# A change to a kernel

A Trainium2 kernel in raw Bass. Each change is traced through the code before it is run; then its result is given, and at the end why.

## The inputs

The reference program's inputs, by name, type and shape:

~~~text
x: float32 [3125, 128]
src: int32 [100000]
dst: int32 [100000]
edge_attr_32: float32 [100000, 32]
edge_type_8: int32 [100000]
edge_weight: float32 [100000]
L0_gnn_weight: float32 [128, 128]
L0_gnn_bias: float32 [128]
L0_gnn_bn_gamma: float32 [128]
L0_gnn_bn_beta: float32 [128]
L1_gnn_weight: float32 [8, 128, 128]
L2_gnn_att: float32 [8, 32]
L3_gnn_Wq: float32 [128, 128]
L3_gnn_bq: float32 [128]
L3_gnn_Wk: float32 [128, 128]
L3_gnn_bk: float32 [128]
L3_gnn_Wv: float32 [128, 128]
L3_gnn_bv: float32 [128]
L3_gnn_We: float32 [32, 8]
L3_gnn_be: float32 [8]
L3_gnn_Wo: float32 [128, 128]
L3_gnn_bo: float32 [128]
~~~

## The kernel

This version passes the check below. Parts that the changes do not touch are left out, as marked.

~~~python
import concourse.bass as bass
from concourse import mybir
from contextlib import ExitStack
F32 = mybir.dt.float32
BF16 = mybir.dt.bfloat16
I32 = mybir.dt.int32
ALU = mybir.AluOpType
ACT = mybir.ActivationFunctionType
AXX = mybir.AxisListType.X
ENG = mybir.EngineType
P = 128
N = 3125
F = 128
# ... lines 14 to 16 left out
HEADS = 8
HD = F // HEADS
NB = -(-N // P)
NBX = NB + 1
# ... lines 21 to 25 left out
REC = 16
# ... lines 27 to 29 left out
BODY = 16
QUAD = 4
HALF = 8
# ... lines 33 to 51 left out
T_REAL = -(-E // P) + NB - 1
# ... lines 53 to 55 left out
QUADS = SPAN // QUAD
DEEP = 4
HOTS = 6
# ... lines 59 to 61 left out
AHEAD = 3
# ... lines 63 to 80 left out
STAGES = 2
# ... lines 82 to 84 left out
TAIL = NQ_FULL - 8
TABS = 9
FOURS = -(-NB // QUAD)
GAT_PARTS = tuple(slice(QUAD * i, QUAD * i + QUAD) for i in range(FOURS - 2)) + (slice(QUAD * (FOURS - 2), NB),)
GAT_STORES = (slice(0, 12), slice(12, 20), slice(20, NB))
LAST_Q = NQ_FULL - len(GAT_PARTS)
# ... lines 91 to 96 stand in the diff
DENSE_FROM = END_AT + 12
DENSE = tuple(range(DENSE_FROM + DENSE_STEP, LAST_Q - 2, DENSE_STEP))
SIDE = tuple(t - (QUAD if t // QUAD in DENSE else 0) for t in range(32, T_REAL - 24, 60))
DENSE_TILES = tuple(QUAD * q + j for q in DENSE for j in range(QUAD))
DENSE_HOTS, WORK_MASKS = 6, 2
DENSE_PARTS = tuple(range(-(-NB * i // 5), -(-NB * (i + 1) // 5)) for i in range(5))
# ... lines 103 to 109 left out
assert SPAN * 2 * F + QUAD * F + 2 * QUAD * HEADS <= T * REC and SPAN * (F + 1) + AHEAD * HALF + (TURNED + HOTS) * QUAD * F + STAGES * QUAD * (F + 1) <= T * REC and ROUNDS * SPAN == T and RING % 2 == RING % AHEAD == 0
# ... lines 111 to 113 left out
def gnn(nc, a, out):
    ctx = ExitStack()
    with ctx:
        def sb(name, shape, dt=F32):
            return ctx.enter_context(nc.sbuf_tensor(name, shape, dt))
        def sem(name):
            return ctx.enter_context(nc.semaphore(name))
# ... lines 121 to 133 left out
        work = sb("work", [P, T * REC])
        scores = sb("scores", [P, T * HEADS])
        flags = sb("flags", [P, CE + 1], BF16)
        X = sb("X", [P, NB, F])
        nodes = sb("nodes", [P, NBX, F])
        acc = sb("acc", [P, NBX, F + HEADS])
        arena = sb("arena", [P, AHEAD * HALF * P + 5 * T])
        dst_local = sb("dst_local", [P, T + BODY])
# ... lines 142 to 152 left out
        iota = sb("iota", [P, P])
# ... lines 154 to 164 left out
        wqkv = sb("wqkv", [P, 3, F])
        wo = sb("wo", [P, F])
        vecs = sb("vecs", [P, 7, F])
# ... lines 168 to 196 left out
        banks = ctx.enter_context(nc.psum_tensor("banks", [P, 8, QUAD * P], F32))
        psA = banks[:, 0:4, :].rearrange("p b (a c) -> p (b a) c", c=256)
        psT = banks[:, 4:6, :].rearrange("p b (q c) -> p b q c", c=P)
# ... lines 200 to 205 left out
        flat_acc_0 = acc[:, :, :].rearrange("p b f -> p (b f)")
        recs = work[:, 0:EC * REC].rearrange("p (c w) -> p c w", w=REC)
        H = work[:, 0:NB * F].rearrange("p (b f) -> p b f", f=F)
        H2 = work[:, NB * F:2 * NB * F].rearrange("p (b f) -> p b f", f=F)
        zero_rows = work[:, 2 * NB * F:2 * NB * F + max(TM_A - P_CUT * EC // P, TM_B - (E - P_CUT * EC) // P) * MSG]
        sc_t = scores[:, :].rearrange("p (t h) -> p t h", h=HEADS)
        msg_ring = work[:, 0:SPAN * MSG].rearrange("p (s w) -> p s w", w=MSG)
        seq0 = SPAN * MSG + AHEAD * HALF
        msg_seq = work[:, seq0:seq0 + SPAN * MSG].rearrange("p (i s f) -> p i s f", i=RING, f=MSG)
        group_rows = [work[:, c * P * REC:(c + 1) * P * REC] for c in range(TC - 1)] + [
# ... lines 216 to 220 left out
        src_local = work[:, SPAN * MSG:SPAN * MSG + AHEAD * HALF]
        oht0 = SPAN * MSG + AHEAD * HALF
        onehot_tq = work[:, oht0:oht0 + TURNED * QUAD * P].rearrange("p (r q c) -> p r q c", q=QUAD, c=P)
        ohq0 = oht0 + TURNED * QUAD * P
        onehot_q = work[:, ohq0:ohq0 + HOTS * QUAD * P].rearrange("p (r q c) -> p r q c", q=QUAD, c=P)
        stage0 = ohq0 + HOTS * QUAD * P
        stage = work[:, stage0:stage0 + STAGES * QUAD * MSG].rearrange("p (r s w) -> p r s w", r=STAGES, w=MSG)
        quad_bank = [psA[:, 2 * i:2 * i + 2, :].rearrange("p a (b c) -> p (a b) c", c=P) for i in range(4)]
        ps_turn = [psT[:, 0, :, :], psT[:, 1, :, :], quad_bank[0], quad_bank[1]]
        ps_got = [psG[:, 0, :, :], psG[:, 1, :, :], quad_bank[2], quad_bank[3]]
        row_ring = work[:, 0:SPAN * F].rearrange("p (s w) -> p s w", w=F)
        dense0 = SPAN * F
        half = NB * F // 2
        node_parts = [part.bitcast(BF16).rearrange("p (b f) -> p b f", f=F) for part in (
            work[:, dense0:dense0 + half], work[:, dense0 + half:dense0 + 2 * half],
            acc[:, :, :].rearrange("p b f -> p (b f)")[:, 2 * T:2 * T + half])]
        dense0 += 2 * half
        dense_hot = work[:, dense0:dense0 + DENSE_HOTS * QUAD * P // 2].bitcast(BF16)\
            .rearrange("p (r e) -> p r e", e=QUAD * P)
        dense0 += DENSE_HOTS * QUAD * P // 2
        dense_mask = [work[:, dense0 + r * QUAD * P:dense0 + (r + 1) * QUAD * P] for r in range(WORK_MASKS)] + [
            arena[:, r * QUAD * P:(r + 1) * QUAD * P] for r in range(NREL - WORK_MASKS)]
        flat_nodes = nodes[:, :, :].rearrange("p b f -> p (b f)")
        dense_key = flat_nodes[:, 0:2 * QUAD * P].rearrange("p (r e) -> p r e", e=QUAD * P).bitcast(I32)
        dense_src, dense_rel = (flat_nodes[:, i * QUAD * P:(i + 1) * QUAD * P] for i in (2, 3))
        gat_ring = work[:, 0:SPAN * (F + HEADS)].rearrange("p (s w) -> p s w", w=F + HEADS)
        kv_ring = work[:, 0:SPAN * 2 * F].rearrange("p (s w) -> p s w", w=2 * F)
        prod = work[:, SPAN * 2 * F:SPAN * 2 * F + QUAD * F]
        raw0 = SPAN * 2 * F + QUAD * F
        raws = work[:, raw0:raw0 + 2 * QUAD * HEADS].rearrange("p (a w) -> p a w", a=2)
        span_oh = arena[:, 0:SPAN * P].rearrange("p (q j c) -> p q j c", j=QUAD, c=P)
        spare = SPAN * P
        seg_a = arena[:, spare:spare + P]
        seg_b = arena[:, spare + P:spare + 2 * P]
        turned = arena[0:HEADS, spare + 2 * P:spare + 3 * P]
        sc_ring = arena[:, spare + 3 * P:spare + 6 * P].rearrange("p (c w) -> p c w", c=CHUNKS)
        spare += 6 * P
        ends_sel = arena[:, spare:spare + 2 * BODY].rearrange("p (a t) -> p a t", a=2)
        ends_in = arena[0:HEADS, spare + 2 * BODY:spare + 4 * BODY].rearrange("p (a t) -> p a t", a=2)
        carry = arena[0:HEADS, spare + 4 * BODY:spare + 6 * BODY + 1]
        carry_col = arena[:, spare + 6 * BODY + 2:spare + 6 * BODY + 4]
        rescale = arena[0:HEADS, spare + 6 * BODY + 4:spare + 6 * BODY + 7]
# ... lines 263 to 272 left out
        sum_sets = banks[:, 2:8, :].rearrange("p b (a c) -> p (b a) c", c=256)
        quad_bases = maps[:, 0:N_BASES].rearrange("p (c v) -> p c v", v=QUAD + 1)
        scan_in = [onehot[:, 0, 4 * i:4 * i + 4, :] for i in range(2)]
        scan_id = [onehot[:, 1, 4 * i:4 * i + 4, :] for i in range(2)]
        ids_row = [onehot[0:HEADS, 2, :, :].rearrange("p a b -> p (a b)")[:, 0:T],
                   onehot[0:HEADS, 0, :, :].rearrange("p a b -> p (a b)")[:, 0:T]]
        same_row = [onehot[0:HEADS, 1, :, :].rearrange("p a b -> p (a b)")[:, 0:T],
                    flat_acc_0[0:HEADS, T:2 * T]]
        rel_oh = arena[:, N_OH:N_OH + REL_BUFS * QUAD * P].rearrange("p (q j c) -> p q j c", j=QUAD, c=P)
# ... lines 282 to 287 stand in the diff
        src_i = scores[:, EC:2 * EC].bitcast(I32)
        typ_i = scores[:, 2 * EC:3 * EC].bitcast(I32)
        w_in = scores[:, 3 * EC:4 * EC]
        key = scores[:, 4 * EC:5 * EC]
        hit = scores[:, 5 * EC:6 * EC]
        cnt = scores[:, 6 * EC:7 * EC]
# ... lines 294 to 296 left out
        flat_acc = acc[:, :, :].rearrange("p b f -> p (b f)")
# ... lines 298 to 301 left out
        ident = ident_w[:, HEADS:HEADS + P]
        place_i = acc[:, :, :].rearrange("p b f -> p (b f)")[:, 0:EC].bitcast(I32)
        sort_rec = acc[:, :, :].rearrange("p b f -> p (b f)")[:, EC:EC + HALF * REC].rearrange(
            "p (c w) -> p c w", w=REC)
        dst_id = acc[:, :, :].rearrange("p b f -> p (b f)")[:, 0:T]
        map_tmp = onehot[:, :, :, :].rearrange("p a b c -> p (a b c)")[:, 0:T]
        map_tmp2 = onehot[:, :, :, :].rearrange("p a b c -> p (a b c)")[:, T:2 * T]
        map_rhs = acc[:, :, :].rearrange("p b f -> p (b f)")[:, T:2 * T]
        tile_no = acc[:, :, :].rearrange("p b f -> p (b f)")[:, 2 * T:3 * T]
        tile_no_i = tile_no.bitcast(I32)
        place_t = acc[:, :, :].rearrange("p b f -> p (b f)")[:, 3 * T:4 * T].bitcast(I32)
        place_t2 = idx_a[:, 0:T]
        def bc(ap, n):
            return ap.rearrange("p (k o) -> p k o", o=1).to_broadcast([ap.shape[0], ap.shape[1], n])
        def rep(ap, n):
            return ap.rearrange("p (o k) -> p o k", o=1).to_broadcast([ap.shape[0], n, ap.shape[1]])
        def blocks_of(engine, row, first, n, top=NB):
# ... lines 319 to 363 left out
        oh_rdy = sem("oh_rdy")
# ... lines 365 to 376 left out
        acc_used = sem("acc_used")
# ... lines 378 to 403 left out
        ln_sd = sem("ln_sd")
        ln_rs = sem("ln_rs")
        h_blk = sem("h_blk")
        h_rdy = sem("h_rdy")
        h_t = sem("h_t")
        h_t_sb = sem("h_t_sb")
# ... lines 410 to 415 stand in the diff
        bn_mm = sem("bn_mm")
        bn_var = sem("bn_var")
        bn_sd = sem("bn_sd")
        out_done = sem("out_done")
        dense_out = sem("dense_out")
        dense_in = [sem(f"dense_in{i}") for i in range(2)]
# ... lines 422 to 447 left out
        def landed(n, q):
            k = q % QUADS
            rows = [[min(QUAD, T_REAL - QUAD * r) - sum(t // QUAD == r for t in beside_tiles)
                     for r in range(k, NQ_FULL, QUADS)] for beside_tiles in (SIDE + DENSE_TILES, SIDE_ATT, SIDE_ATT)]
            return sent(k) + 16 * (sum(sum(r) for r in rows[:n]) + sum(rows[n][:q // QUADS + 1]))
        at_in = {"1": 0, "2": 1, "3": 2}
        at_beside = {ph: tuple(len(range(k, len(SIDE), 2)) + n * len(range(k, len(SIDE_ATT), 2)) for k in range(2))
                     for n, ph in enumerate(("2", "3"))}
# ... lines 456 to 460 left out
        tab_2 = [k + (i < len(GAT_STORES)) for i, k in enumerate(tab_1)]
        tab_at = {1: tab_1, 2: tab_2, 3: [k + (i < len(KV_PARTS)) for i, k in enumerate(tab_2)]}
        def attr_rounds(engine, start, stop, first, second, steps=range(ATT_STEPS)):
# ... lines 464 to 467 left out
                        second(g, i - 1)
            if stop - start == 1:
                round_(start)
            else:
                with engine.Fori(start, stop) as g:
                    round_(g)
# ... lines 474 to 483 stand in the diff
                engine.wait_ge(h_blk, at_blk[n] + b + 1)
            else:
                engine.wait_ge(h_rdy, at_rdy[n] + 1)
        def wait_if(engine, semaphore, value):
            if not (isinstance(value, int) and value == 0):
                engine.wait_ge(semaphore, value)
# ... lines 490 to 494 left out
        def field_out(copy, engine, s):
# ... lines 496 to 498 left out
            ts = slice(c * P, c * P + k)
            ps = psT[:, s % 2, :, 0:k]
            if w == 0:
                ins = copy(fields[:, 0:4, ts], ps)
            elif w == 1:
                ins = copy(fields[:, 4, ts], ps[:, 0, :])
            else:
                h = 4 * (w - 2)
                ins = copy(sc_t[:, ts, h:h + 4].rearrange("p t h -> p h t"), ps)
# ... lines 508 to 519 left out
        def pout(b):
            return psA[:, 4 * (b % 2):4 * (b % 2) + 4, :].rearrange("p a b -> p (a b)")
        @block.sync
        def _(sp):
            def edge_rows(dst, name, done):
                for rows in (slice(0, EP16), slice(EP16, EP)):
                    sp.dma_start(dst[rows, :], a[name].rearrange("(p c) -> p c", c=EC)[rows, :]).then_inc(done, 16)
# ... lines 527 to 545 left out
            sp.dma_start(rec.rearrange("(p c) w -> p (c w)", c=EC), work[:, 0:EC * REC]).then_inc(rec_out, 16)
# ... lines 547 to 549 left out
            with sp.If(unsorted):
                sp.wait_ge(so_pass, 1)
                sp.dma_start(work[:, 0:EC * REC], rec2.rearrange("(p c) w -> p (c w)", c=EC)).then_inc(so_in, 16)
# ... lines 553 to 556 left out
            def side_store(idx, tiles):
                k = len(tiles)
                with nc.allow_non_contiguous_dma("one index of each partition, for the rows of a tile"):
# ... lines 560 to 569 left out
            def load_turned(n, table, ring):
# ... lines 571 to 573 left out
                rows = ()
                for q in range(NQ_FULL):
# ... lines 576 to 582 left out
                    if 0 <= i < len(SIDE_ATT):
                        if k == 0:
                            sp.wait_ge(beside_out[i % 2], 16 * (at[i % 2] + i // 2))
                        if k % 2 == 0:
                            _, rows = nc.values_load_multi_w_load_instructions(
# ... lines 588 to 590 left out
                        for j in range(SIDE_ROWS):
                            row = SIDE_ROWS * k + j
                            sp.dma_start(beside[row:row + 1, i % 2, 0:width],
                                         table[bass.ds(rows[SIDE_ROWS * (k % 2) + j], 1), :]).then_inc(beside_in[i % 2], 16)
# ... lines 595 to 675 left out
            for b in range(NB):
                sp.wait_ge(h_out, NB + b + 1)
# ... lines 678 to 684 left out
            for i, t in enumerate(SIDE):
                if i >= 2:
                    sp.wait_ge(beside_out[i % 2], 16 * (i // 2))
                for g in range(0, P, BODY):
                    if keys and DENSE[keys[0]] - 2 * DENSE_STEP <= t // QUAD - 2 * QUADS + 2 * g // BODY:
                        load_keys(keys.pop(0))
                    _, rows = nc.values_load_multi_w_load_instructions(
# ... lines 692 to 703 left out
            for i, bs in enumerate(GAT_STORES):
                sp.wait_ge(h_out, 2 * NB + bs.stop)
# ... lines 706 to 709 left out
            for i, k in enumerate(KV_PARTS):
                sp.wait_ge(h_out, 3 * NB + b0 + k)
                sp.dma_start(kv_table[b0 * P:(b0 + k) * P, :].rearrange("(b p) w -> p b w", p=P),
                             kv_stage[:, b0:b0 + k, :]).then_inc(tab_out[i], 16)
# ... lines 714 to 716 left out
            sp.wait_ge(h_out, 4 * NB + half)
            sp.dma_start(out[0:half * P, :].rearrange("(b p) f -> p b f", p=P), X[:, 0:half, :])\
                .then_inc(out_done, 16)
            sp.wait_ge(h_out, 5 * NB)
            sp.dma_start(out[half * P:(NB - 1) * P, :].rearrange("(b p) f -> p b f", p=P), X[:, half:NB - 1, :])\
                .then_inc(out_done, 16)
            sp.dma_start(out[(NB - 1) * P:N, :], X[0:NLAST, NB - 1, :]).then_inc(out_done, 16)
            sp.wait_ge(out_done, 48)
        @block.gpsimd
        def _(pool):
# ... lines 727 to 729 left out
            nc.gpsimd.iota(iota_i[:], pattern=[[1, P]], base=0, channel_multiplier=0).then_inc(iota_set, 1)
            nc.gpsimd.iota(node_no_i[:], pattern=[[1, 1]], base=0, channel_multiplier=1).then_inc(iota_set, 1)
            nc.gpsimd.iota(tile_no_i, pattern=[[1, T]], base=0, channel_multiplier=0).then_inc(iota_set, 1)
# ... lines 733 to 738 left out
            nc.gpsimd.affine_select(out=head_mask[:], in_=head_mask[:], compare_op=ALU.is_ge, fill=0.0, base=0,
                                    pattern=[[-HD, HEADS]], channel_multiplier=1).then_inc(iota_set, 1)
# ... lines 741 to 747 left out
            pool.wait_ge(h_t, NB)
# ... lines 749 to 816 left out
            for n, table, ring in ((2, gat_table, gat_ring), (3, kv_table, kv_ring)):
                if n == 3:
                    pool.wait_ge(acc_used, 1)
                    nc.gpsimd.memset(acc[:, :, :], 0.0).then_inc(added, 2 * HALF)
# ... lines 821 to 831 left out
        def _(act):
# ... lines 833 to 835 left out
            for rows in (slice(0, NLAST16), slice(NLAST16, NLAST)):
                act.dma_start(X[rows, NB - 1, :], a["x"][(NB - 1) * P:N, :][rows, :]).then_inc(x_in, 16)
# ... lines 838 to 861 left out
            def std(n):
                act.wait_ge(ln_var, at_ln[n - 1] + 1)
                nc.scalar.activation(col[:, 4, :], col[:, 3, :], ACT.Sqrt).then_inc(ln_sd, 1)
            def part_rows(n, i, bs, to):
                act.wait_ge(ln_var, at_ln[n] + i + 1)
                nc.scalar.activation(col[:, 4, bs], col[:, 3, bs], ACT.Sqrt).then_inc(ln_sd, 1)
                act.wait_ge(ln_rs, at_ln[n] + i + 1)
                return [lambda b=b: nc.scalar.activation(to(b), X[:, b, :], ACT.Relu, bias=col[:, 6, b:b + 1],
                                                         scale=col[:, 5, b:b + 1]).then_inc(h_blk, 1)
                        for b in range(bs.start, bs.stop)]
            def norm(n, b):
                if b in early:
                    if b == 0:
                        act.wait_ge(ln_rs, at_ln[n] + 1)
                    nc.scalar.activation(H[:, b, :], X[:, b, :], ACT.Relu, bias=col[:, 6, b:b + 1],
                                         scale=col[:, 5, b:b + 1]).then_inc(h_blk, 1)
            def transpose_out(n, b):
                act.wait_ge(h_t, n * NB + b + 1)
                nc.scalar.activation(hT[:, b % 2, :], psT[:, b % 2, 0, :], ACT.Copy).then_inc(h_t_sb, 1)
            def soft_out(n, ex):
# ... lines 882 to 889 left out
                def together(q):
                    act.wait_ge(apart_rdy, (n - 1) * NQ_FULL + q + 1)
                    nc.scalar.activation(span_oh[:, q % QUADS, :, :], span_oh[:, q % QUADS, :, :], ACT.Relu,
                                         bias=ones[:, 0:1], scale=-1.0).then_inc(oh_rdy, 1)
# ... lines 894 to 929 left out
            for b in range(NB):
                if b + 1 < NB:
                    transpose_out(0, b + 1)
                act.wait_ge(h_mm, b + 1)
                nc.scalar.activation(nodes[:, b, :], pout(b)[:, 0:F], ACT.Copy).then_inc(h_out, 1)
# ... lines 935 to 953 left out
            for q in range(NQ_FULL):
# ... lines 955 to 958 left out
                nc.scalar.activation(onehot_tq[:, q % TURNED, :, :], ps_turn[q % DEEP], ACT.Copy).then_inc(oht_rdy, 1)
# ... lines 960 to 970 left out
            part_starts = [p.start for p in REL_PARTS]
            held = {"rows": []}
            def norm_next():
                if not held["rows"] and part_starts:
                    i = len(REL_PARTS) - len(part_starts)
                    part_starts.pop(0)
                    held["rows"] = part_rows(1, i, REL_PARTS[i], lambda b: nodes[:, b, :])
                if held["rows"]:
                    held["rows"].pop(0)()
# ... lines 980 to 982 left out
            for b in range(NB):
                new_part = b + 1 in [p.start for p in REL_PARTS]
                if b + 2 not in [p.start for p in REL_PARTS]:
# ... lines 986 to 990 left out
                act.wait_ge(h_mm, NB + b + 1)
                if b >= TABS:
                    act.wait_ge(tab_out[b % TABS], 16 * (b // TABS + tab_late[b % TABS]))
                nc.scalar.activation(rel_stage[:, b % TABS, 0:REL_ACT], pout(b)[:, 0:REL_ACT], ACT.Copy)\
# ... lines 995 to 997 left out
            def apart(q):
                if q >= REL_BUFS:
                    act.wait_ge(agg, at_agg["1"] + QUAD * (q - REL_BUFS + 1))
                for t in range(QUAD * q, QUAD * q + QUAD):
                    ins = nc.scalar.activation(rel_oh[:, q % REL_BUFS, t % QUAD, :], iota[:, :], ACT.Abs,
                                               bias=dst_local[:, t:t + 1], scale=-1.0)
                ins.then_inc(apart_rdy, 1)
            def together(q):
                act.wait_ge(apart_rdy, q + 1)
                nc.scalar.activation(rel_oh[:, q % REL_BUFS, :, :], rel_oh[:, q % REL_BUFS, :, :], ACT.Relu,
                                     bias=ones[:, 0:1], scale=-1.0).then_inc(oh_rdy, 1)
            def copy_ids(m):
                act.wait_ge(ids_turned, m + 1)
                nc.scalar.activation(scan_id[m % 2], spare_bank.rearrange("p (j c) -> p j c", c=P), ACT.Copy).then_inc(ids_copied, 1)
# ... lines 1012 to 1018 left out
            def four_out(i):
                b, k = QUAD * i, min(QUAD, NB - QUAD * i)
                act.wait_ge(h_t, 2 * NB + b + k)
                if i >= 2:
                    act.wait_ge(h_mm, 2 * NB + QUAD * (i - 1))
                nc.scalar.activation(h4T[:, i % 2, 0:k, :], banks[:, i, :].rearrange("p (q c) -> p q c", c=P)[:, 0:k, :],
                                     ACT.Copy).then_inc(h_t_sb, k)
            for i, bs in enumerate(GAT_PARTS):
                for row in part_rows(2, i, bs, lambda b: acc[:, b, 0:F]):
                    row()
                if 0 < i < len(GAT_PARTS) - 1:
                    four_out(i - 1)
                if i == len(GAT_PARTS) - 2:
                    four_out(i)
# ... lines 1033 to 1044 stand in the diff
        @block.tensor
        def _(pe):
            def node_products(n, weights):
                def wait_block(b):
                    if n < 4:
                        wait_rows(pe, n, b)
                    elif b == 0:
                        pe.wait_ge(h_rdy, at_rdy[n] + 1)
                rows = nodes if n == 1 else H
                wait_block(0)
                nc.tensor.transpose(psT[:, 0, 0, :], rows[:, 0, :], ident).then_inc(h_t, 1)
                part_starts = [p.start for p in REL_PARTS] if n == 1 else []
                def turn_next(b):
                    wait_block(b + 1)
                    nc.tensor.transpose(psT[:, (b + 1) % 2, 0, :], rows[:, b + 1, :], ident).then_inc(h_t, 1)
                for b in range(NB):
                    if b + 1 < NB and b + 1 not in part_starts:
                        turn_next(b)
                    pe.wait_ge(h_t_sb, n * NB + b + 1)
                    if b >= 2:
                        pe.wait_ge(h_out, n * NB + b - 1)
                        if n == 1:
                            pe.wait_ge(h_out_act, b - 1)
                    if n == 4 and b + 2 == nodes_part(1).start:
                        pe.wait_ge(h_rdy, at_rdy[n] + 2)
                    at = 0
                    for w in weights:
                        width = w.shape[1] * (w.shape[2] if len(w.shape) > 2 else 1)
                        ins = nc.tensor.matmul(pout(b)[:, at:at + width], hT[:, b % 2, :], w, start=True, stop=True)
                        at += width
                    ins.then_inc(h_mm, 1)
                    if b + 1 in part_starts:
                        turn_next(b)
            def turn_four(i):
                b, k = QUAD * i, min(QUAD, NB - QUAD * i)
                wait_rows(pe, 2, b + k - 1)
                for j in range(k):
                    ins = nc.tensor.transpose(banks[:, i, j * P:(j + 1) * P], acc[:, b + j, 0:F], ident)
                ins.then_inc(h_t, k)
            def head_products(i):
                b, k = QUAD * i, min(QUAD, NB - QUAD * i)
                pe.wait_ge(h_t_sb, 2 * NB + b + k)
                for j in range(k):
                    ins = nc.tensor.matmul(banks[:, i, 16 * j:16 * (j + 1)], h4T[:, i % 2, j, :],
                                           att_blk[:], start=True, stop=True)
                ins.then_inc(h_mm, k)
            def soft_pass(n, rows, width, sum_rows):
                ph = f"{n}"
                def fetch(q, blocks):
# ... lines 1094 to 1096 left out
                    for j in range(QUAD):
                        ins = nc.tensor.matmul(psG[:, q % 2, j, 0:width], oht_ring[r][:, j * P:(j + 1) * P], rows(blocks[j]),
# ... lines 1099 to 1105 left out
                def sum_quad(q, places):
# ... lines 1107 to 1109 left out
                    pe.wait_ge(oh_rdy, at_oh[ph] + q + 1)
# ... lines 1111 to 1117 left out
                def turn_scores(i, q):
                    pe.wait_ge(quad_rdy, at_quad[ph] + min(q, NQ_FULL))
                    pe.wait_ge(diff_rdy, at_chunk[ph] + i - 1)
                    nc.tensor.transpose(turn_bank[:, 0:P], sc_ring[:, (i - 1) % CHUNKS, :], ident).then_inc(sc_turned, 1)
# ... lines 1122 to 1133 left out
                def turn_shifts(i):
                    pe.wait_ge(diff_rdy, at_chunk[ph] + i)
                    nc.tensor.transpose(link_bank[:, 64:64 + P], seg_a, ident).then_inc(diff_turned, 1)
# ... lines 1137 to 1225 left out
            for s, (c, w) in enumerate(turns):
# ... lines 1227 to 1231 left out
                rows = group_rows[c].rearrange("p (e w) -> p e w", w=REC)
# ... lines 1233 to 1237 left out
            pe.wait_ge(h_out, NB)
            def turn(q):
                pe.wait_ge(oh_rdy, q + 1)
# ... lines 1241 to 1266 left out
            for h in range(TM // HALF):
# ... lines 1268 to 1270 left out
                pe.wait_ge(oh_rdy, at_oh["0b"] + h + 1)
# ... lines 1272 to 1290 left out
            node_products(1, [w_rel[:, 0:4, :], w_rel[:, 4:8, :]])
            def turn_ids(m):
                pe.wait_ge(ids_wide, m + 1)
                pe.wait_ge(ids_copied, m)
                for j in range(min(QUAD, BODIES - QUAD * m)):
                    ins = nc.tensor.transpose(spare_bank[:, j * P:(j + 1) * P], scan_in[m % 2][:, j, :], ident)
                ins.then_inc(ids_turned, 1)
            def spread_ends(i):
                row, half = (0, 0, P - 1, P - 1, 0)[i], slice((i % 2) * (T // 2), (i % 2 + 1) * (T // 2))
                pe.wait_ge(ids_copied, SETS)
                pe.wait_ge(ends_copied, i)
                what = dst_id[:, half] if i < 4 else dst_local[:, 0:T:BODY]
                nc.tensor.matmul(spare_bank[0:HEADS, 0:what.shape[1]], ident[:, row:row + 1].to_broadcast([P, HEADS]), what,
                                 start=True, stop=True).then_inc(tile_ends, 1)
            def dense_part(k, s):
# ... lines 1306 to 1311 left out
                for b in DENSE_PARTS[s] if s < len(DENSE_PARTS) else ():
                    n = k * NB + b
                    pe.wait_ge(hot_rdy, n + 1)
                    for i, part in enumerate(node_parts):
# ... lines 1316 to 1318 left out
                for r in DENSE_REL.get(s, ()):
                    if r == 0:
                        pe.wait_ge(mask_rdy, (k + 1) * NREL)
                        nc.tensor.matmul(spare_bank, nil[:, 0:P], rep(nil[:, 0:P], QUAD), start=True, stop=False)
# ... lines 1323 to 1326 left out
                    if r == NREL - 1:
                        ins = nc.tensor.matmul(spare_bank, nil[:, 0:P], rep(nil[:, 0:P], QUAD), start=False, stop=True)
                    ins.then_inc(mask_used, 1)
            pe.wait_ge(h_out, 2 * NB)
            pe.wait_ge(h_out_act, NB)
            zero_blocks(True)
            for q in range(NQ_FULL):
# ... lines 1334 to 1339 left out
                pe.wait_ge(oh_rdy, at_oh["1"] + q + 1)
                if q in DENSE:
                    pe.wait_ge(dense_set, DENSE.index(q) + 1)
                else:
                    pe.wait_ge(quad_dma[q % QUADS], landed(0, q))
                for i, t in enumerate(SIDE):
# ... lines 1346 to 1359 left out
                        head_products(i - 3)
            turn_four(4)
            head_products(3)
            head_products(4)
            turn_four(5)
            turn_four(6)
# ... lines 1366 to 1372 stand in the diff
        def _(dve):
            V = nc.vector
            def drain():
                dve.drain()
            def row_stats(b0, b1):
                for b in range(b0, b1):
                    V.bn_stats(stats[:, b, :], X[:, b, :])
            def row_vars(bs):
                drain()
                V.tensor_tensor(col[:, 0, bs], stats[:, bs, 1], stats[:, bs, 4], ALU.add)
                V.tensor_tensor(col[:, 1, bs], stats[:, bs, 1], stats[:, bs, 4], ALU.subtract)
                V.tensor_tensor(col[:, 2, bs], stats[:, bs, 2], stats[:, bs, 5], ALU.add)
                drain()
                V.tensor_tensor(col[:, 3, bs], col[:, 1, bs], col[:, 1, bs], ALU.mult)
                V.tensor_scalar(col[:, 7, bs], col[:, 0, bs], 0.5, None, ALU.mult)
                drain()
                V.scalar_tensor_tensor(col[:, 2, bs], col[:, 3, bs], F / 4.0, col[:, 2, bs], ALU.mult, ALU.add)
                drain()
                V.tensor_scalar(col[:, 3, bs], col[:, 2, bs], 1.0 / F, LN_EPS, ALU.mult, ALU.add).then_inc(ln_var, 1)
            def row_scales(count, bs):
                dve.wait_ge(ln_sd, count)
                V.reciprocal(col[:, 5, bs], col[:, 4, bs])
                drain()
                V.scalar_tensor_tensor(col[:, 6, bs], col[:, 7, bs], -1.0, col[:, 5, bs], ALU.mult, ALU.mult)\
                    .then_inc(ln_rs, 1)
            def layernorm(n):
                row_stats(0, NB)
                row_vars(slice(0, NB))
                V.tensor_tensor(H[:, late, :], X[:, late, :], bc(col[:, 7, late], F), ALU.subtract)
                row_scales(at_ln[n - 1] + 1, slice(0, NB))
                V.scalar_tensor_tensor(H[:, late, :], H[:, late, :], 0.0, bc(col[:, 5, late], F), ALU.max, ALU.mult)\
                    .then_inc(h_rdy, 1)
            def block_out(n, b, put):
                dve.wait_ge(h_mm, n * NB + b + 1)
                put(b, pout(b)).then_inc(h_out, 1)
            def soft_pass(n, f0, weights, score):
                ph, d0 = f"{n}", (F if f0 == 0 else 0)
                def segments(ch):
# ... lines 1411 to 1416 left out
                    V.tensor_tensor(ends_sel, rep(tile_sel[:], 2), bc(seg_b[:, ::P - 1], BODY), ALU.mult)\
                        .then_inc(ends_rdy, 1)
                def carries(ch):
# ... lines 1420 to 1429 left out
                    for d in range(2):
                        ins = V.tensor_tensor(carry_exp[:, d, :].rearrange("p (t h) -> p t h", h=HEADS),
                                              rep(ident[0:HEADS, 0:HEADS], BODY),
                                              bc(carry[:, d * (BODY + 1):d * (BODY + 1) + BODY], HEADS), ALU.mult)
# ... lines 1434 to 1461 left out
                def scale_first(ch, block):
# ... lines 1463 to 1465 left out
                    rows = acc[:, bass.ds(block, 1), f0:f0 + F].rearrange("p o (h d) -> p (o h) d", d=HD)
                    V.tensor_tensor(rows, rows, bc(by, HD), ALU.mult).then_inc(scaled, 1)
                    den = acc[:, bass.ds(block, 1), d0:d0 + HEADS]
                    V.tensor_tensor(den, den, by.rearrange("p (o h) -> p o h", o=1), ALU.mult).then_inc(scaled, 1)
# ... lines 1470 to 1475 left out
                def weigh(i, k, q):
                    if 0 <= q - 8 < NQ_FULL:
                        dve.wait_ge(ex_rdy, at_chunk[ph] + i - 1)
                        rows, ex = weights(QUAD * ((q - 8) % QUADS))
# ... lines 1480 to 1482 left out
                        rows = rows.rearrange("p s (h d) -> p s h d", d=HD)
                        V.tensor_tensor(rows, rows, ex.rearrange("p s (h o) -> p s h o", o=1)
                                        .to_broadcast([P, QUAD, HEADS, HD]), ALU.mult).then_inc(wgt_rdy, 1)
# ... lines 1486 to 1512 left out
            def shares(eps_op, f0):
                den, d0 = H2[:, :, 0:HEADS], (F if f0 == 0 else 0)
                V.tensor_scalar(den, acc[:, 0:NB, d0:d0 + HEADS], 1e-10, None, eps_op)
                drain()
                V.reciprocal(den, den)
                drain()
                for i in range(2):
                    bs = nodes_part(i)
                    k = bs.stop - bs.start
                    ins = V.tensor_tensor(H[:, bs, :].rearrange("p b (h d) -> p b h d", d=HD),
                                          acc[:, bs, f0:f0 + F].rearrange("p b (h d) -> p b h d", d=HD),
                                          den[:, bs, :].rearrange("p b (h o) -> p b h o", o=1)
                                          .to_broadcast([P, k, HEADS, HD]), ALU.mult)
                    if f0:
                        ins.then_inc(h_rdy, 1)
                if not f0:
                    ins.then_inc(acc_used, 1)
# ... lines 1530 to 1559 left out
            V.tensor_tensor(X[:, :, :], X[:, :, :], H, ALU.add).then_inc(work_free, 1)
# ... lines 1561 to 1704 left out
            for m in range(3):
# ... lines 1706 to 1723 left out
                if m == 2:
                    ps = psA[:, 0:2, :].rearrange("p a b -> p (a b)")
                    V.tensor_copy(maps[96:P, B_COL:B_COL + TM_B + HALF], ps[96:P, 0:TM_B + HALF])
                    V.tensor_scalar(src_lo_b, ps[:, 0:TM_B], float(P), None, ALU.mult)
                    drain()
                    continue
                for c in range(2):
                    ps = psA[:, 4 * m + 2 * c:4 * m + 2 * c + 2, :].rearrange("p a b -> p (a b)")[:, 0:T // 2]
                    cs = slice(c * (T // 2), (c + 1) * (T // 2))
                    V.tensor_copy(maps[32 * m:32 * m + 32, cs], ps[32 * m:32 * m + 32, :])
                    V.tensor_scalar((src_lo if m else block_lo)[:, cs], ps, float(P), None, ALU.mult)
                    if m == 0:
                        V.tensor_scalar(map_tmp2[:, c * NH:(c + 1) * NH], ps[:, ::QUAD], float(NBX - QUAD), None, ALU.min)
# ... lines 1737 to 1739 left out
                for c in range(2):
                    ps = psA[64:96, 2 * c:2 * c + 2, :].rearrange("p a b -> p (a b)")[:, 0:T // 2]
                    V.tensor_tensor(maps[64:96, c * (T // 2):(c + 1) * (T // 2)].rearrange("p (q j) -> p q j", j=QUAD),
                                    ps.rearrange("p (q j) -> p q j", j=QUAD),
                                    bc(map_tmp2[64:96, c * NH:(c + 1) * NH], QUAD), ALU.subtract)
# ... lines 1745 to 1756 left out
            V.tensor_tensor(dst_local[:, 0:T], fields[:, 0, :], block_lo[:], ALU.subtract)
# ... lines 1758 to 1762 left out
            V.tensor_scalar(map_tmp, dst_local[:, 0:T], float(P), None, ALU.is_lt)
            V.tensor_scalar(map_tmp2, dst_local[:, 0:T], 0.0, None, ALU.is_ge)
# ... lines 1765 to 1776 left out
            V.tensor_tensor(fields[:, 0, :], fields[:, 0, :], tile_no, ALU.subtract)
            drain()
            V.tensor_tensor(fields[:, 0, :], fields[:, 0, :], map_tmp, ALU.mult)
            drain()
            V.tensor_tensor(idx_a[:, 0:T], fields[:, 0, :], tile_no, ALU.add).then_inc(tiles_set, 1)
            def hot_deep(i):
# ... lines 1783 to 1790 stand in the diff
            for i, q in enumerate(ORDER):
                if i + HOTS - 1 < NQ_FULL:
                    hot_deep(i + HOTS - 1)
                dve.wait_ge(got, i + 1)
                if q < NQ_A:
                    to, made = msg_ring[:, QUAD * (q % QUADS):QUAD * (q % QUADS) + QUAD, :], quad_rdy
                    if q >= QUADS:
                        dve.wait_ge(quad_dma[q % QUADS], sent(q % QUADS, q // QUADS))
                        for n, t in enumerate(SIDE_L0):
                            if t // QUAD == q - QUADS:
                                dve.wait_ge(apart_in[n % 2], 16 * (n // 2 + 1))
                else:
                    j = q - NQ_A
                    to, made = stage[:, j % STAGES, :, :], stage_rdy
                    if j >= STAGES:
                        dve.wait_ge(stage_out[j % STAGES], 16 * (j // STAGES))
                V.tensor_tensor(to[:, :, 0:F], ps_got[i % DEEP],
                                bc(weight[:, QUAD * q:QUAD * q + QUAD], F), ALU.mult)
                V.tensor_copy(to[:, :, F], src_f[:, QUAD * q:QUAD * q + QUAD]).then_inc(made, 1)
# ... lines 1810 to 1812 left out
            V.tensor_copy(iota_ps, iota[:, :])
            drain()
            def prepare(h):
# ... lines 1816 to 1823 left out
                V.tensor_tensor(onehot[:, b, :, :], rep(iota_ps, HALF), bc(local, P), ALU.is_equal).then_inc(oh_rdy, 1)
            dve.wait_ge(oh_rdy, at_oh["0b"])
# ... lines 1826 to 1833 left out
            for i in range(2):
                bs = nodes_part(i)
                dve.wait_ge(sums_done, i + 1)
                V.tensor_tensor(H[:, bs, :], block_sums[:, bs, :], rep(vecs[:, 0, :], bs.stop - bs.start), ALU.add)\
# ... lines 1838 to 1842 left out
            fold(H, bn[:, 1, :])
# ... lines 1844 to 1846 left out
            for i in range(2):
                bs = nodes_part(i)
                V.tensor_tensor(H[:, bs, :], H[:, bs, :], rep(bn[:, 0, :], bs.stop - bs.start), ALU.subtract)\
# ... lines 1850 to 1855 left out
            V.reciprocal(bn[:, 3, :], bn[:, 2, :])
            drain()
            V.tensor_tensor(bn[:, 3, :], bn[:, 3, :], vecs[:, 1, :], ALU.mult)
            drain()
            def rel_out(b, ps):
                if b >= TABS:
                    dve.wait_ge(tab_out[b % TABS], 16 * (b // TABS + tab_late[b % TABS]))
                return V.tensor_copy(rel_stage[:, b % TABS, REL_ACT:1024], ps[:, REL_ACT:1024])
            made = 0
            for i, bs in enumerate(REL_PARTS):
                n = bs.stop - bs.start
                mid = bs.start + n // 2
# ... lines 1868 to 1897 left out
            def widen(m):
                k = min(QUAD, BODIES - QUAD * m)
                V.tensor_copy(scan_in[m % 2][:, 0:k, :].rearrange("p a (t h) -> p (a t) h", h=HEADS),
                              bc(dst_id[:, QUAD * BODY * m:BODY * (QUAD * m + k)], HEADS)).then_inc(ids_wide, 1)
# ... lines 1902 to 1931 left out
            V.tensor_reduce(tile_sel[:], ident.rearrange("p (t h) -> p t h", h=HEADS), AXX, ALU.add)
            V.tensor_reduce(head_sel[:], ident.rearrange("p (t h) -> p h t", h=HEADS), AXX, ALU.add)
# ... lines 1934 to 1940 left out
            V.tensor_tensor(sc_t, sc_t, rep(be[:], T), ALU.add)
            def dense_quad(k):
# ... lines 1943 to 1951 left out
                for b in range(NB):
# ... lines 1953 to 1955 left out
                    V.tensor_scalar(dense_hot[:, n % DENSE_HOTS, :], dense_src, thr[:, b:b + 1], node_no[:, 0:1],
                                    ALU.subtract, ALU.is_equal).then_inc(hot_rdy, 1)
                dve.wait_ge(hot_used, (k + 1) * NB)
                for r in range(NREL):
                    V.scalar_tensor_tensor(dense_mask[r], dense_rel, float(r), spare_bank,
                                           ALU.is_equal, ALU.mult).then_inc(mask_rdy, 1)
# ... lines 1962 to 1967 left out
            for i, part in enumerate(node_parts):
                for b in range(0, NB, 5):
                    V.tensor_copy(part[:, b:b + 5, :], nodes[:, b:b + 5, :])
                    drain()
                    if i < 2:
                        V.tensor_tensor(nodes[:, b:b + 5, :], nodes[:, b:b + 5, :], part[:, b:b + 5, :], ALU.subtract)
                drain()
            V.memset(nodes[:, 0, 0:1], 0.0).then_inc(parts_set, 1)
            for k in range(len(DENSE)):
                dense_quad(k)
            def heads_out(i):
                b, k = QUAD * i, min(QUAD, NB - QUAD * i)
                dve.wait_ge(h_mm, 2 * NB + b + k)
                ps = banks[:, i, 0:16 * k].rearrange("p (j w) -> p j w", w=16)
                V.tensor_copy(acc[:, b:b + k, F:F + HEADS], ps[:, :, 0:HEADS])
                V.tensor_copy(s_dst[:, b:b + k, :], ps[:, :, HEADS:2 * HEADS]).then_inc(h_out, k)
            for i, bs in enumerate(GAT_PARTS):
                dve.wait_ge(sums_done, 2 + i + 1)
                V.tensor_tensor(X[:, bs, :], X[:, bs, :], block_sums[:, bs, :], ALU.add)
                drain()
                row_stats(bs.start, bs.stop)
                row_vars(bs)
                row_scales(at_ln[2] + i + 1, bs)
                if i >= 3:
                    heads_out(i - 3)
            for i in range(len(GAT_PARTS) - 3, FOURS):
# ... lines 1994 to 1996 left out
            V.memset(acc[:, :, :], 0.0).then_inc(added, 2 * HALF)
            def gat_score(q, to):
                r = q % QUADS
                raw = raws[:, q % 2, :].rearrange("p (s h) -> p s h", h=HEADS)
                V.tensor_tensor(raw, psG[:, q % 2, :, 0:HEADS], gat_ring[:, QUAD * r:QUAD * r + QUAD, F:F + HEADS], ALU.add)\
                    .then_inc(sum_rdy, 1)
                dve.wait_ge(sum_rdy, q + 1)
# ... lines 2004 to 2020 stand in the diff
                V.tensor_tensor(prod.rearrange("p (s w) -> p s w", w=F), psG[:, q % 2, :, :],
                                kv_ring[:, QUAD * r:QUAD * r + QUAD, 0:F], ALU.mult).then_inc(prod_rdy, 1)
                dve.wait_ge(prod_rdy, q + 1)
                V.tensor_reduce(raw, prod.rearrange("p (s d) -> p s d", d=HD), AXX, ALU.add).then_inc(sum_rdy, 1)
                dve.wait_ge(sum_rdy, NQ_FULL + q + 1)
                V.scalar_tensor_tensor(to, raw, float(HD) ** -0.5, scores[:, QUAD * HEADS * q:QUAD * HEADS * (q + 1)],
                                       ALU.mult, ALU.add).then_inc(quad_rdy, 1)
            soft_pass(3, HEADS, lambda s: (kv_ring[:, s:s + QUAD, F:2 * F], kv_ring[:, s:s + QUAD, F - HEADS:F]), kv_score)
            shares(ALU.add, HEADS)
            for b in range(NB):
                block_out(4, b, lambda b, ps: V.tensor_tensor(X[:, b, :], X[:, b, :], ps[:, 0:F], ALU.add))
# ... lines 2032 to 2048 left out
~~~

## The check

Each version is built for the chip and then run in the instruction-level simulator with its race detector on. The run must end, and the outputs must be finite and agree with the reference within bounds. A version can fail by a data race, a semaphore race, a deadlock, NaN or inf, wrong values, a read of memory that it has not written, or a refusal by the build. The simulator fills memory that was never written with NaN and refuses most reads of bytes that still belong to an earlier tile.

## Change 1, to the kernel above

~~~diff
--- before.py
+++ after.py
@@ -91,6 +91,7 @@
 REL_PARTS = (slice(0, 5), slice(5, 13), slice(13, NB))
 REL_ACT = 512
 KV_PARTS = (7, 7, 6, 4, 1)
+NORM_PARTS = (slice(0, 4), slice(4, 11), slice(11, NB))
 SET_AT = 4
 END_AT = SET_AT + SETS + 2
 DENSE_STEP = 9
@@ -282,6 +283,8 @@
         spare_bank = banks[:, 7, :]
         beside = bn[:, :, :].rearrange("p (s a) f -> p s (a f)", s=2)
         rel_stage = work[:, NB * F:NB * F + TABS * NREL * F].rearrange("p (r w) -> p r w", r=TABS)
+        rows_t = work[:, NB * F:2 * NB * F].rearrange("p (b f) -> p b f", f=F)
+        scan_den = work[:, 4 * NB * F:4 * NB * F + NB * HEADS].rearrange("p (b h) -> p b h", h=HEADS)
         kv_stage = work[:, 2 * NB * F:4 * NB * F].rearrange("p (b w) -> p b w", w=2 * F)
         h4T = work[:, 2 * NB * F:2 * NB * F + 2 * QUAD * P].rearrange("p (r q c) -> p r q c", r=2, c=P)
         dst_i = scores[:, 0:EC].bitcast(I32)
@@ -410,6 +413,8 @@
         h_mm = sem("h_mm")
         h_out = sem("h_out")
         h_out_act = sem("h_out_act")
+        q_mm = sem("q_mm")
+        q_out = sem("q_out")
         tab_out = [sem(f"tab_out{i}") for i in range(TABS)]
         msgs_done = sem("msgs_done")
         bn_in = sem("bn_in")
@@ -474,10 +479,10 @@
         def nodes_part(i):
             return slice(0, NB // 2) if i == 0 else slice(NB // 2, NB)
         early, late = range(NB // 2), slice(NB // 2, NB)
-        rows_by_act = [NB // 2, NB, NB, NB // 2]
+        rows_by_act = [NB // 2, NB, NB, NB]
         at_blk = [sum(rows_by_act[:n]) for n in range(4)]
         at_rdy = [sum(k < NB for k in rows_by_act[:n]) for n in range(5)]
-        ln_parts = [1, len(REL_PARTS), len(GAT_PARTS), 1]
+        ln_parts = [1, len(REL_PARTS), len(GAT_PARTS), len(NORM_PARTS)]
         at_ln = [sum(ln_parts[:n]) for n in range(4)]
         def wait_rows(engine, n, b):
             if b < rows_by_act[n]:
@@ -1033,12 +1038,19 @@
             for i in range(FOURS - 2, FOURS):
                 four_out(i)
             soft_out(2, lambda c: gat_ring[:, BODY * c:BODY * (c + 1), F:F + HEADS])
-            std(4)
-            norm(3, 0)
-            norm(3, 1)
+            rows = part_rows(3, 0, NORM_PARTS[0], lambda b: H[:, b, :])
+            starts = [p.start for p in NORM_PARTS]
             for b in range(NB):
-                norm(3, b + 2)
-                transpose_out(3, b)
+                if rows:
+                    rows.pop(0)()
+                if rows and b == 0:
+                    rows.pop(0)()
+                if b + 1 in starts:
+                    i = starts.index(b + 1)
+                    rows = part_rows(3, i, NORM_PARTS[i], lambda b: H[:, b, :])
+                    rows.pop(0)()
+                act.wait_ge(h_t, 3 * NB + b + 1)
+                nc.scalar.activation(rows_t[:, b, :], psT[:, b % 2, 0, :], ACT.Copy).then_inc(h_t_sb, 1)
             soft_out(3, lambda c: kv_ring[:, BODY * c:BODY * (c + 1), F - HEADS:F])
             for b in range(NB):
                 transpose_out(4, b)
@@ -1366,7 +1378,26 @@
             head_products(5)
             head_products(6)
             soft_pass(2, lambda r: s_dst[:, bass.ds(r, 1), :], HEADS, lambda s: gat_ring[:, s, :])
-            node_products(3, [wqkv[:, :, :]])
+            wait_rows(pe, 3, 0)
+            nc.tensor.transpose(psT[:, 0, 0, :], H[:, 0, :], ident).then_inc(h_t, 1)
+            for b in range(NB):
+                if b + 1 < NB:
+                    wait_rows(pe, 3, b + 1)
+                    nc.tensor.transpose(psT[:, (b + 1) % 2, 0, :], H[:, b + 1, :], ident).then_inc(h_t, 1)
+                pe.wait_ge(h_t_sb, 3 * NB + b + 1)
+                if b >= 2:
+                    pe.wait_ge(h_out, 3 * NB + b - 1)
+                nc.tensor.matmul(pout(b)[:, 0:2 * F], rows_t[:, b, :], wqkv[:, 1:3, :], start=True, stop=True)\
+                    .then_inc(h_mm, 1)
+            pe.wait_ge(h_out, 4 * NB)
+            for i in range(FOURS):
+                if i >= 4:
+                    pe.wait_ge(q_out, i - 3)
+                for b in range(QUAD * i, min(QUAD * (i + 1), NB)):
+                    ins = nc.tensor.matmul(banks[:, i % 4, P * (b % QUAD):P * (b % QUAD + 1)], rows_t[:, b, :],
+                                           wqkv[:, 0, :], start=True, stop=True)
+                ins.then_inc(q_mm, 1)
+            pe.wait_ge(q_out, FOURS)
             soft_pass(3, lambda r: nodes[:, bass.ds(r, 1), :], F, lambda s: kv_ring[:, s, F - HEADS:2 * F])
             node_products(4, [wo[:]])
         @block.vector
@@ -1783,8 +1814,10 @@
                 q = ORDER[i]
                 if i >= HOTS:
                     dve.wait_ge(tr_done, i - HOTS + 1)
-                V.tensor_tensor(onehot_q[:, i % HOTS, :, :], rep(iota[:, :], QUAD),
-                                bc(dst_local[:, QUAD * q:QUAD * q + QUAD], P), ALU.is_equal).then_inc(oh_rdy, 1)
+                for j in range(QUAD):
+                    ins = V.tensor_scalar(onehot_q[:, i % HOTS, j, :], iota[:, :],
+                                          dst_local[:, QUAD * q + j:QUAD * q + j + 1], None, ALU.is_equal)
+                ins.then_inc(oh_rdy, 1)
             dve.wait_ge(group_t, 2 * TC + 4)
             for i in range(HOTS - 1):
                 hot_deep(i)
@@ -2004,17 +2037,52 @@
                 V.scalar_tensor_tensor(to, raws[:, q % 2, :], 0.2, raws[:, q % 2, :], ALU.mult, ALU.max)\
                     .then_inc(quad_rdy, 1)
             soft_pass(2, 0, lambda s: (gat_ring[:, s:s + QUAD, 0:F], gat_ring[:, s:s + QUAD, F:F + HEADS]), gat_score)
-            shares(ALU.max, 0)
-            drain()
-            V.tensor_tensor(X[:, :, :], X[:, :, :], H, ALU.add)
-            drain()
-            layernorm(4)
-            def kv_out(b, ps):
-                V.tensor_tensor(nodes[:, b, :], ps[:, 0:F], vecs[:, 3, :], ALU.add)
-                return V.tensor_tensor(kv_stage[:, b, :], ps[:, F:3 * F],
-                                       vecs[:, 4:6, :].rearrange("p a f -> p (a f)"), ALU.add)
-            for b in range(NB):
-                block_out(3, b, kv_out)
+            den = scan_den[:, :, :]
+            V.tensor_scalar(den, acc[:, 0:NB, F:F + HEADS], 1e-10, None, ALU.max)
+            drain()
+            V.reciprocal(den, den)
+            drain()
+            def kv_out(b):
+                block_out(3, b, lambda b, ps: V.tensor_tensor(
+                    kv_stage[:, b, :], ps[:, 0:2 * F], vecs[:, 4:6, :].rearrange("p a f -> p (a f)"), ALU.add))
+            made = 0
+            for i, bs in enumerate(NORM_PARTS):
+                k, mid = bs.stop - bs.start, (bs.start + bs.stop) // 2
+                ins = V.tensor_tensor(H[:, bs, :].rearrange("p b (h d) -> p b h d", d=HD),
+                                      acc[:, bs, 0:F].rearrange("p b (h d) -> p b h d", d=HD),
+                                      den[:, bs, :].rearrange("p b (h o) -> p b h o", o=1)
+                                      .to_broadcast([P, k, HEADS, HD]), ALU.mult)
+                if i == len(NORM_PARTS) - 1:
+                    ins.then_inc(acc_used, 1)
+                if i == 2:
+                    kv_out(made)
+                    made += 1
+                drain()
+                V.tensor_tensor(X[:, bs, :], X[:, bs, :], H[:, bs, :], ALU.add)
+                if i == 2:
+                    kv_out(made)
+                    made += 1
+                drain()
+                row_stats(bs.start, mid)
+                if i:
+                    kv_out(made)
+                    made += 1
+                row_stats(mid, bs.stop)
+                if i == 2:
+                    kv_out(made)
+                    made += 1
+                row_vars(bs)
+                if i:
+                    kv_out(made)
+                    made += 1
+                row_scales(at_ln[3] + i + 1, bs)
+            for b in range(made, NB):
+                kv_out(b)
+            for i in range(FOURS):
+                b, k = QUAD * i, min(QUAD, NB - QUAD * i)
+                dve.wait_ge(q_mm, i + 1)
+                V.tensor_tensor(nodes[:, b:b + k, :], banks[:, i % 4, 0:k * P].rearrange("p (q c) -> p q c", c=P),
+                                rep(vecs[:, 3, :], k), ALU.add).then_inc(q_out, 1)
             V.tensor_tensor(X[:, :, :], X[:, :, :], rep(vecs[:, 6, :], NB), ALU.add)
             def kv_score(q, to):
                 r, raw = q % QUADS, raws[:, q % 2, :]
~~~

### Trace

1. The hunks in order.
- `NORM_PARTS` adds three row slices: 0..3, 4..10 and 11..24.
- `rows_t` is a view of `work` columns 3200..6399, and `scan_den` a view of 12800..12999.
- `q_mm` and `q_out` are new semaphores.
- `rows_by_act[3]` becomes 25 and `ln_parts[3]` becomes 3.
- The Activation part makes all rows of phase 3, and copies transposes to `rows_t[:, b, :]` instead of `hT`.
- The PE part forms K and V first, then Q from `rows_t` into banks 0..3.
- `hot_deep` builds each one-hot with four `tensor_scalar` instructions.
- The Vector part splits the norm into parts, interleaves `kv_out`, and writes `nodes` from the Q banks.

2. Counts. `at_blk` is [0, 12, 37, 62]. Phase 3 waits on `h_blk` 63..87, and Activation adds 25. `at_rdy` is [0, 1, 1, 1, 1]. Phase 4 waits for `h_rdy` 2 and 3; one increment comes from the remaining layernorm and two from `shares(ALU.add, HEADS)`. `GAT_PARTS` has six entries, so `at_ln` is [0, 1, 4, 10]. The three parts wait for 11, 12 and 13 on `ln_var`, `ln_sd` and `ln_rs`, and each part adds one to each. The removed `layernorm(4)` takes its `h_rdy` with it, and the lowered base agrees.

3. Activation trips. At b=0 rows 0 and 1 are made, at b=1 row 2, at b=2 row 3. At b=3 the list is empty, 4 is in `starts`, and part 1 begins with row 4. At b=10 part 2 begins with row 11; b=23 makes row 24. PE trip b needs row b+1, which is always made before the copy of block b.

4. Can the interleaving deadlock? During part 1 Vector calls `kv_out(0)` and `kv_out(1)`, which need rows 0..2, all of part 0. During part 2 it calls 2..6. Block 3 needs row 4 for the preceding transpose, and part 1's `row_scales` is already done. Block 6 needs row 7. Vector then waits for `ln_sd` 13. Activation reaches that Sqrt at b=10 after the transpose of block 9, issued in PE trip 8. PE trip 7 needs `h_out` 3*NB+6, and seven increments exist by then. The chain moves.

5. PSUM in the K/V loop. `pout(b)[:, 0:2 * F]` is 256 columns in bank 0 or 2; reuse waits for `h_out` 3*NB+b-1, which is block b-2. Transposes use banks 4 and 5, and overwriting block b-1's bank follows trip b-1's `h_t_sb` wait. For Q, `pe.wait_ge(h_out, 4 * NB)` frees banks 0..3. At i=4 bank 0 waits for `q_out` 1; at i=6 bank 2 waits for 3. Each product is closed, so repeated `start=True` in a bank destroys no partial sum. `pe.wait_ge(q_out, FOURS)` makes all seven groups of `nodes` ready before soft pass 3.

6. The Vector rewrite. `scan_den` is written by `V.tensor_scalar(den, ...)`, then drained, inverted and drained before use. It ends at 13000; the size `T * REC` rests on left-out constants. `rel_stage` stays below it, ending at 3200+9*NREL*128, and `gat_ring` and `kv_ring` start at column 0. Is each `H` to `X` dependency drained? Yes: `drain()` stands between the multiply and the add, and again before `row_stats`. `acc_used` rides on the third multiply, the last read of `acc`, and both earlier multiplies are followed by drains. The operands of `kv_out` are one PSUM input and one SBUF input, which is legal.

7. `hot_deep`. The pointer scalar is a [P, 1] slice of `dst_local`, made long before and followed by printed drains. The four writes fill slots j=0..3 of one ring entry, and the last carries one `oh_rdy`. The Trainium skill describes VectorE as a strict FIFO. The count stays one per quad.

8. Who overwrites the bytes of `rows_t`? `rows_t` is `work[:, 3200:6400]`. `kv_ring` is `work[:, 0:SPAN * 2 * F]`. `q - 8` in `weigh` beside `q % QUADS` points to QUADS=8 and SPAN=32, so the ring is columns 0..8191 with 256 per slot. Slots 12..24 then cover all of `rows_t`; slot 13 covers columns 3328..3583, which are `rows_t` blocks 1 and 2. The first ring fill, quads 3 to 6, writes these bytes by DMA.

9. When are these bytes last read? Formerly the transposed rows went to `hT`, and `H` was finished with before the last `h_out`. Now PE reads `rows_t[:, b, :]` a second time, after `pe.wait_ge(h_out, 4 * NB)`, for b=0..24. That same last `h_out` also releases sync: `sp.wait_ge(h_out, 3 * NB + b0 + k)` with b0+k=25, then the final store and its `tab_out`. So the store of the table and the Q products start from the same event, on unordered queues.

10. Does anything order the gather after Q? A gather of `kv_table` naturally needs the stores' `tab_out`, and `kv_ring` overlaying `kv_stage` needs it too. Neither carries word of Q. The semaphores that do are new, so all their uses are in the diff: `q_mm` is awaited only by Vector, `q_out` only by PE. Neither sync nor pool awaits them. Pool's printed wait in phase 3, `acc_used`, is met in the norm's third part, before K and V are finished. After Q, the `X` addition increments nothing. Pool lines 821 to 831 and sync's 571 to 573 and 576 to 582 are left out; but they are unchanged, and a first-round wait there would have to be on something soft pass 3 itself signals after `q_out`. No printed line shows such a wait.

11. Is the overlap also real in time? PE has 25 fp32 products to issue, with three `q_out` waits among them, while the last store has one block. The Trainium skill puts a DMA's fixed cost near 2 µs, so the first gathers can land while Q runs. Values may survive, since low blocks are read early, yet the accesses stay unordered. Slot 24 covers block 23 and block 24, the last ones read.

12. Weighing. Semaphore counts, banks, drains and the progress chain hold. The one open fault is the PE read of `rows_t` for Q against the DMA fill of `kv_ring` slots 12..24, write after read, with no printed edge between them. The remaining doubt is a hidden wait in the gather code. The forecast is a data race reported in SBUF `work` at the start of phase 3.

Verdict before the run: it fails with a data race (chance of passing: 21 in 100).

### Result

The version failed with a data race.

~~~text
RaceCondition: Single-core race (core 0)
WRITE(work) without proper synchronization with prior op READ(work) which is PE instruction #8806, but this WRITE is only synchronized with PE instructions through #8805. The current op is SDMA packets on SWDGE queue 0 (qPoolDynamic) engines 0,1,2,3,4,5,6,7,8,9,10,11,12,13,14,15 (#2382 on engine 0).
Prior Instruction I-106118 :  PE Matmult wait:S[h_out]>=100 out=[dt.float32@banks_set:[[4096, 128], [1, 128]]] in=[dt.float32@wqkv_set:[[384, 128], [1, 128]], dt.float32@work_set+3200:[[13056, 128], [1, 128]]] start_tensor_calc=True stop_tensor_calc=True tile_size=(128, 128) tile_position=(0, 0) 
Current Instruction I-49784 :  PL DMACopy out=[dt.float32@work_set+3072:[[13056, 128], [1, 256]]] in=[dt.float32@kv_table_set:[[256, 3200], [1, 256]], dt.int32@idx_a_set+12:[[832, 128], [1, 1]], R[Pool_last_index_49782]] queue=qPoolDynamic mode=Copy oob_is_err=True cce_op=AluOpType.bypass single_packet=False ant_dge_precooked=False  update:S[quad_dma3]+=16
~~~

## Trying a fix

Steps 8 to 10 found this fault. The write at `work_set+3072` is `kv_ring` slot 12, columns 3072 to 3327; PE #8806, waiting for `h_out` 100, reads `rows_t` block 0 at 3200. Pool must await all seven `q_mm` increments before gathering.

~~~diff
--- before.py
+++ after.py
@@ -824,4 +824,5 @@
                     pool.wait_ge(acc_used, 1)
                     nc.gpsimd.memset(acc[:, :, :], 0.0).then_inc(added, 2 * HALF)
+                    pool.wait_ge(q_mm, FOURS)
                 for i in range(TABS):
                     pool.wait_ge(tab_out[i], 16 * tab_at[n][i])
~~~

`q_mm` rises once on the last product of each group, so `FOURS`, seven, covers every read of `rows_t`. The products need no phase 3 gather, and the memset is issued before the new wait, so no cycle arises. No space is added. The remaining risk is a first-round ring write issued by sync in left-out lines, or another race that this one hid. `SIDE` starts at tile 32, which makes an early side row unlikely if `SIDE_ATT` does likewise. Chance of passing: 83 in 100.

The patched version passed the check.

The run confirms that holding Pool until `q_mm` reaches `FOURS` removes the reported race and that no further failure follows; the patched version was not run on a chip. The patch cures the fault and keeps the whole change. It gives up some overlap: the slots below 12 and above 24 hold none of `rows_t`, yet their gathers wait too. A wait just before the gather of quad 3 would spare slots 0 to 11, likely in left-out lines.

## Why change 1 failed

The deciding rule, that a DMA write must be ordered after an engine's read of the same bytes, comes from the message. Before the change `node_products` read `hT` in one product per block, closed by `h_mm` and `h_out`, so the table store's release already covered every read. The skill overview calls unsynchronised access a real hazard, so a chip could compute Q from K/V rows. Not run there; block 0, read first, may survive.

The trace in hindsight. The forecast before the first run was right, for the right cause. Steps 8 to 10 decided it, and they hold except for the ring size in step 8; the patched version, which adds only a Pool wait on `q_mm`, bears them out.

Step 8 inferred QUADS=8, SPAN=32 and a ring of columns 0..8191 from `q - 8`, and that is false. The message gives `work` rows of 13056 elements, so `T * REC` makes T 816, and the printed assert `ROUNDS * SPAN == T` cannot hold with SPAN=32 and a whole number of rounds. The three P-wide chunks of `sc_ring`, with BODY=16 slots each, point to SPAN=48 and QUADS=12, so to a ring of columns 0..12287. Slots 12 to 24, and with them quads 3 to 6, cover `rows_t` all the same, because a slot's place depends on its width of 256 alone. Step 10 rested on left-out gather lines, and the message settles that no hidden wait orders the gather after this product. The timing in step 11 remains unproven.

To carry over. When a change makes an engine read staged rows again after the event that releases the next phase, check that a semaphore raised after the second read reaches every DMA that refills those bytes, including rings under another name.
